# A change to a kernel

A Trainium2 kernel in raw Bass. Each change is traced through the code before it is run; then its result is given, and at the end why.

## The inputs

From the reference program:

~~~python
kernel_name = 'mk_dlrm_tower_d1_rec_r8_03b613'
~~~

The reference program's inputs, by name, type and shape:

~~~text
r_dense_proj: float32 [2048, 128]
ids: int32 [2048, 26]
tbl_0: float32 [12500, 128]
tbl_1: float32 [12500, 128]
tbl_2: float32 [125000, 128]
tbl_3: float32 [1000, 128]
tbl_4: float32 [12500, 128]
tbl_5: float32 [12500, 128]
tbl_6: float32 [12500, 128]
tbl_7: float32 [1250, 128]
tbl_8: float32 [12500, 128]
tbl_9: float32 [1250, 128]
tbl_10: float32 [1250, 128]
tbl_11: float32 [12500, 128]
tbl_12: float32 [1000, 128]
tbl_13: float32 [1000, 128]
tbl_14: float32 [1000, 128]
tbl_15: float32 [1250, 128]
tbl_16: float32 [1000, 128]
tbl_17: float32 [1000, 128]
tbl_18: float32 [1000, 128]
tbl_19: float32 [1000, 128]
tbl_20: float32 [1000, 128]
tbl_21: float32 [1250, 128]
tbl_22: float32 [1250, 128]
tbl_23: float32 [1250, 128]
tbl_24: float32 [12500, 128]
tbl_25: float32 [1250, 128]
W_top1: float32 [607, 512]
b_top1: float32 [512]
W_top2: float32 [512, 256]
b_top2: float32 [256]
W_top3: float32 [256, 1]
~~~

## The kernel

This version passes the check below. Lines that stand in the diff are not repeated here, as marked.

~~~python
import concourse.bass as bass
from concourse import mybir
from contextlib import ExitStack
P = 128
TABLE_ROWS = [12500, 12500, 125000, 1000, 12500, 12500, 12500, 1250, 12500, 1250, 1250, 12500, 1000,
              1000, 1000, 1250, 1000, 1000, 1000, 1000, 1000, 1250, 1250, 1250, 12500, 1250]
BATCH, D, H1, H2 = 2048, 128, 512, 256
FEATURES = len(TABLE_ROWS)
VECS = FEATURES + 1
TILES = BATCH // P
PAIRS = TILES // 2
COLS = 2 * P
HC1, HC2 = H1 // P, H2 // P
STEPS = [([4, 13, 14], 8), ([15, 17, 18], 8), ([19, 20, 21], 8), ([26], 10)]
SEL_P = 125
NSEL = sum(len(fs) for fs, _ in STEPS)
STEP_AT = [sum(len(fs) for fs, _ in STEPS[:q]) for q in range(len(STEPS))]
WIDEST = max(len(fs) for fs, _ in STEPS)
# ... lines 19 to 26 stand in the diff
SLOT_OF_GROUP = [sum(len(g) for g in GROUPS[:k]) for k in range(NGROUPS)]
ORDER = [0] + [f for fs, _ in STEPS for f in fs] + [f for g in GROUPS for f in g]
assert sorted(ORDER) == list(range(VECS))
SEL_POS, GATHER_POS = 1, 1 + NSEL
N_PER = VECS - 1
RECTANGLES = [[(0, 8, 11, 27)],
              [(8, 17, 17, 27), (0, 4, 4, 11), (0, 3, 1, 4)],
              [(17, 22, 22, 27), (8, 12, 12, 17), (4, 8, 8, 11), (4, 7, 5, 8), (8, 11, 9, 12),
               (12, 16, 13, 17), (17, 21, 18, 22), (22, 26, 23, 27)]]
PLACED = []
CHUNK_SIZES = []
for _k, _rectangles in enumerate(RECTANGLES):
    _row = 0
    for _n0, _n1, _m0, _m1 in _rectangles:
        PLACED.append((_k, _row, (_n0, _n1, _m0, _m1)))
# ... lines 42 to 49 stand in the diff
UNIT_USES = HC1 + HC2 + 1
LAST_USES = (PAIRS - 1) * UNIT_USES
DENSE_SLOTS = 3
def pair_row(n, m):
    return D + n * N_PER - n * (n - 1) // 2 + (m - n - 1)
def weight_rows():
    for k, row, (n0, n1, m0, m1) in PLACED:
        for n in range(n0, n1):
# ... lines 58 to 117 stand in the diff
    f32, f32r, i32 = mybir.dt.float32, mybir.dt.float32r, mybir.dt.int32
    ALU = mybir.AluOpType
    ACT = mybir.ActivationFunctionType
    ctx = ExitStack()
    with ctx:
        def sb(name, shape, dt=f32):
            return ctx.enter_context(nc.sbuf_tensor(name, shape, dt))
        def bank(name):
            return ctx.enter_context(nc.psum_tensor(name, [P, 512], f32))
        def sem(name):
            return ctx.enter_context(nc.semaphore(name))
        ident = sb("ident", [P, P])
# ... lines 130 to 136 stand in the diff
        gathered = sb("gathered", [P, 2, NGATHER, D])
        dense = sb("dense", [P, DENSE_SLOTS, COLS])
        vecs = sb("vecs", [P, VEC_SLOTS, P, VECS])
        products_all = sb("products", [P, N_PER, P])
        packed = sb("packed", [P, NPAIRCHUNKS, COLS])
        packed_hi = sb("packed_hi", [P, NPAIRCHUNKS, COLS], f32r)
        packed_lo = sb("packed_lo", [P, NPAIRCHUNKS, COLS], f32r)
        w1_hi = sb("w1_hi", [P, NPAIRCHUNKS, H1], f32r)
        w1_lo = sb("w1_lo", [P, NPAIRCHUNKS, H1], f32r)
        w1_dense = sb("w1_dense", [P, H1])
        w2_sb = sb("w2_sb", [P, HC1, H2])
        small = sb("small", [P, HC1 + 2 * HC2])
# ... lines 149 to 156 stand in the diff
        w1_tail = packed[:, 0:H1 // COLS, :].rearrange("p c b -> p (c b)")
        bank_s = [bank(f"bank_s{k}") for k in range(4)]
        bank_m = bank("bank_m")
        bank_t = bank("bank_t")
        bank_g = [bank(f"bank_g{k}") for k in range(2)]
        s_ident0, s_ident, s_iota, s_rows = sem("s_ident0"), sem("s_ident"), sem("s_iota"), sem("s_rows")
        s_ids, s_small, s_w1d, s_w1p, s_w2 = sem("s_ids"), sem("s_small"), sem("s_w1d"), sem("s_w1p"), sem("s_w2")
        s_raw = [sem(f"s_raw{k}") for k in range(NSEL)]
        s_hi, s_lo = sem("s_hi"), sem("s_lo")
        s_w1_hi, s_w1_lo, s_w1sum = sem("s_w1_hi"), sem("s_w1_lo"), sem("s_w1sum")
        s_spread = [sem(f"s_spread{k}") for k in range(SPREAD_SLOTS)]
        s_dense = [sem(f"s_dense{k}") for k in range(DENSE_SLOTS)]
        s_gath = [[sem(f"s_gath{s}_{g}") for g in range(NGROUPS)] for s in range(2)]
# ... lines 170 to 187 stand in the diff
            f = [f for fs, _ in STEPS for f in fs][k]
# ... lines 189 to 194 stand in the diff
            return products_all[32 * (t % 2):32 * (t % 2) + N_PER, :, :]
        def pack_part(engine, t, n):
            k, row, (n0, n1, m0, m1) = PLACED[n]
# ... lines 198 to 211 stand in the diff
            def load_dense(i):
                if i >= DENSE_SLOTS:
                    sp.wait_ge(s_mlp, use_of(i - DENSE_SLOTS, HC1 - 1) + 1)
                sp.dma_start(dense[:, i % DENSE_SLOTS, :], dense_t[:, i * COLS:(i + 1) * COLS]) \
                    .then_inc(s_dense[i % DENSE_SLOTS], 16)
            def pack(t):
                sp.wait_ge(s_g_act, 2 * t + 2)
# ... lines 219 to 234 stand in the diff
            sp.dma_start(small[:, :], small_cols).then_inc(s_small, 16)
            load_dense(1)
            sp.wait_ge(s_lo, 9)
            sp.dma_start(w1_raw, w1_pairs).then_inc(s_w1p, 16)
            for t in range(TILES):
                pack(t)
                if t % 2 == 1 and t // 2 + 2 < PAIRS:
                    load_dense(t // 2 + 2)
            sp.wait_ge(s_m_act, use_of(PAIRS - 1, UNIT_USES - 1) + 1)
            sp.dma_start(out.rearrange("(p t) o -> p (t o)", t=TILES), y[:, :]).then_inc(s_out, 16)
            sp.wait_ge(s_out, 16)
        @block.gpsimd
        def _(pool):
            pool.memset(ident[:, :], 0.0).then_inc(s_ident0, 1)
            pool.iota(row8_i[:, :], pattern=[[1, 8]], base=0, channel_multiplier=8).then_inc(s_iota, 1)
            pool.iota(row10_i[:, :], pattern=[[1, 10]], base=0, channel_multiplier=10).then_inc(s_iota, 1)
            pool.wait_ge(s_ident0, 1)
            pool.affine_select(out=ident[:, :], in_=ident[:, :], compare_op=ALU.not_equal, fill=1.0,
                               base=0, pattern=[[-1, P]], channel_multiplier=1).then_inc(s_ident, 1)
            pool.wait_ge(s_ids, 16)
            for t in range(TILES):
                for g, features in enumerate(GROUPS):
                    if t >= 2:
                        pool.wait_ge(s_t, (t - 2) * NGROUPS + g + 1)
                    for j, f in enumerate(features):
                        pool.indirect_dma_start(
                            out=gathered[:, t % 2, SLOT_OF_GROUP[g] + j, :], out_offset=None, in_=tables[f - 1][:, :],
                            in_offset=bass.IndirectOffsetOnAxis(ap=ids_all[:, t, f - 1:f], axis=0)) \
                            .then_inc(s_gath[t % 2][g], 16)
            pool.wait_ge(s_g_act, 2 * TILES)
            pool.wait_ge(s_g_dve, 2 * TILES)
            for n in LAST_BY_POOL:
# ... lines 267 to 286 stand in the diff
                                                start=part is hi and c == 0 and at == 0,
                                                stop=part is lo and c == chunks - 1, skip_group_check=True)
                last.then_inc(s_sel, 1)
            def group(t, g):
                u = t * NGROUPS + g
                if u == 0:
                    pe.wait_ge(s_ident, 1)
                if u >= 1:
                    pe.wait_ge(s_t_act, u)
                n = len(GROUPS[g])
                pe.wait_ge(s_gath[t % 2][g], 16 * n * (t // 2 + 1))
                for j in range(n):
                    last = nc.tensor.transpose(bank_t[:, j * P:(j + 1) * P],
                                               gathered[:, t % 2, SLOT_OF_GROUP[g] + j, :], ident[:, :])
                last.then_inc(s_t, 1)
            def multiply(t, piece):
                i, s = divmod(t, 2)
# ... lines 304 to 310 stand in the diff
                for r in rows:
                    for j in range(4):
                        b = h * 64 + j * GRAM_ROWS + r
                        last = nc.tensor.matmul(bank_g[h][32 * j:32 * j + N_PER, r * N_PER:(r + 1) * N_PER],
                                                vecs[:, t % VEC_SLOTS, b, 0:N_PER], vecs[:, t % VEC_SLOTS, b, 1:VECS],
                                                start=True, stop=True)
# ... lines 317 to 324 stand in the diff
                    dense_part(unit, c)
            def hidden1_part(unit, c):
                use = use_of(unit, c)
                dst = mlp_bank(use)[:, 0:COLS]
                if c == 0:
                    if unit == 0:
                        pe.wait_ge(s_w1sum, 1)
                        pe.wait_ge(s_w1_lo, 1)
# ... lines 333 to 344 stand in the diff
                if unit == 0 and c == 0:
                    pe.wait_ge(s_w2, 16)
                if c > 0:
                    pe.wait_ge(s_m_act, use if use < LAST_USES else use - 3)
                for k in range(HC1):
                    if c == 0:
                        pe.wait_ge(s_m_act, use if use < LAST_USES else use_of(unit, k) + 1)
                    last = nc.tensor.matmul(mlp_bank(use)[:, 0:COLS], w2_sb[:, k, c * P:(c + 1) * P],
                                            hidden1[:, k, :], start=k == 0, stop=k == HC1 - 1)
                last.then_inc(s_mlp, 1)
            def out_part(unit):
                use = use_of(unit, UNIT_USES - 1)
                if unit == 0:
                    pe.wait_ge(s_small, 16)
                pe.wait_ge(s_m_act, use)
                for s in range(COLS // P):
                    for k in range(HC2):
                        last = nc.tensor.matmul(mlp_bank(use)[:, s:s + 1], hidden2[:, k, s * P:(s + 1) * P],
                                                small[:, HC1 + HC2 + k:HC1 + HC2 + k + 1], start=k == 0, stop=k == HC2 - 1)
                last.then_inc(s_mlp, 1)
            for step in PLAN:
                if step[0] == "select":
                    select(*step[1:])
                elif step[0] == "group":
                    group(*step[1:])
                elif step[0] == "products":
                    multiply(*step[1:])
                elif step[0] == "dense":
                    last_dense(*step[1:])
                elif step[0] == "hidden1":
                    hidden1_part(*step[1:])
                elif step[0] == "hidden2":
                    hidden2_part(*step[1:])
                elif step[0] == "out":
                    out_part(*step[1:])
        @block.scalar
        def _(act):
            def store(dst, src):
                return nc.scalar.activation(dst, src, ACT.Copy)
            def split_table(k):
# ... lines 385 to 402 stand in the diff
                    j += run
                last.then_inc(s_ev, 1)
            def store_group(t, g):
                i, s = divmod(t, 2)
                u = t * NGROUPS + g
                n, pos = len(GROUPS[g]), GATHER_POS + SLOT_OF_GROUP[g]
                act.wait_ge(s_t, u + 1)
                if g == 0:
                    if t >= VEC_SLOTS:
                        act.wait_ge(s_g, 2 * (t - VEC_SLOTS) + 2)
                    act.wait_ge(s_dense[i % DENSE_SLOTS], 16 * (i // DENSE_SLOTS + 1))
                    store(vecs[:, t % VEC_SLOTS, :, 0], dense[:, i % DENSE_SLOTS, s * P:(s + 1) * P])
                store(vecs[:, t % VEC_SLOTS, :, pos:pos + n].rearrange("p b n -> p n b"),
                      bank_t[:, 0:n * P].rearrange("p (n b) -> p n b", n=n)).then_inc(s_t_act, 1)
# ... lines 417 to 424 stand in the diff
                for j in (0, 1):
                    b = h * 64 + j * GRAM_ROWS
                    last = store(products(t)[:, :, b:b + GRAM_ROWS],
# ... lines 428 to 447 stand in the diff
                    last = store(packed_hi[0:rows, k, :], packed[0:rows, k, :])
                last.then_inc(s_packed_hi, 1)
            def relu(use, dst, col):
                act.wait_ge(s_mlp, use + 1)
                nc.scalar.activation(dst, mlp_bank(use)[:, 0:COLS], ACT.Relu, bias=small[:, col:col + 1]).then_inc(s_m_act, 1)
            def hidden_part(unit, k):
                if unit == 0 and k == 0:
                    act.wait_ge(s_small, 16)
                    act.wait_ge(s_lo, NSEL)
                relu(use_of(unit, k), hidden[:, k, :], k)
            def out_part(unit):
                use = use_of(unit, UNIT_USES - 1)
                act.wait_ge(s_mlp, use + 1)
                store(y[:, 2 * unit:2 * unit + 2], mlp_bank(use)[:, 0:2]).then_inc(s_m_act, 1)
            for step in PLAN:
                if step[0] == "evict":
                    evict(*step[1:])
                elif step[0] == "group":
# ... lines 466 to 473 stand in the diff
                    split_table(*step[1:])
                elif step[0] == "w1":
                    act.wait_ge(s_w1p, 16)
                    store(w1_hi[:, :, :], w1_raw).then_inc(s_w1_hi, 1)
                elif step[0] == "split":
                    split(*step[1:])
                elif step[0] == "hidden1":
                    hidden_part(*step[1:])
                elif step[0] == "hidden2":
                    hidden_part(step[1], HC1 + step[2])
                elif step[0] == "out":
                    out_part(*step[1:])
        @block.vector
        def _(dve):
            dve.wait_ge(s_iota, 2)
            nc.vector.tensor_copy(row8[:, :], row8_i[:, :])
            nc.vector.tensor_copy(row10[:, :], row10_i[:, :]).then_inc(s_rows, 1)
            dve.wait_ge(s_rows, 1)
            def split_table(k):
                hi, lo, raw, _ = table_of(k)
                dve.wait_ge(s_hi, k + 1)
# ... lines 495 to 518 stand in the diff
                    last = nc.vector.tensor_copy(products(t)[:, :, b:b + GRAM_ROWS],
                                                 bank_g[h][32 * j:32 * j + N_PER, 0:GRAM_ROWS * N_PER]
                                                 .rearrange("p (r m) -> p m r", r=GRAM_ROWS))
                last.then_inc(s_g_dve, 1)
            def split(unit):
                dve.wait_ge(s_packed_hi, unit + 1)
                for k, rows in enumerate(CHUNK_SIZES):
                    last = nc.vector.tensor_tensor(packed_lo[0:rows, k, :], packed[0:rows, k, :],
                                                   packed_hi[0:rows, k, :].bitcast(f32), ALU.subtract)
                last.then_inc(s_packed_lo, 1)
            def split_weights():
                dve.wait_ge(s_w1d, 32)
                nc.vector.tensor_tensor(w1_dense[:, :], w1_dense[:, :], w1_tail, ALU.add).then_inc(s_w1sum, 1)
                dve.wait_ge(s_w1_hi, 1)
                nc.vector.tensor_tensor(w1_lo[:, :, :], w1_raw, w1_hi[:, :, :].bitcast(f32), ALU.subtract) \
# ... lines 534 to 541 stand in the diff
                    for number in range(HOT_SLOTS):
                        build(number)
                elif step[0] == "w1":
                    split_weights()
                elif step[0] == "copy":
                    store_products(*step[1:])
                elif step[0] == "split":
                    split(*step[1:])
def kernel(**inputs):
    import numpy as np
    from concourse import bacc
    from concourse.bass_utils import run_bass_kernel_spmd
    nc = bacc.Bacc("TRN2", target_bir_lowering=False, num_devices=1, dynamic_dma_scratch_size=4096)
    arrays, aps = {}, {}
    def give(name, a):
        a = np.ascontiguousarray(a)
        arrays[f"in_{name}"] = a
        aps[name] = nc.dram_tensor(f"in_{name}", a.shape, mybir.dt.from_np(a.dtype), kind="ExternalInput").ap()
        return aps[name]
    ids = np.asarray(inputs["ids"]).reshape(P, TILES, FEATURES)
    columns = ids.transpose(2, 1, 0)
    selected = [f - 1 for fs, _ in STEPS for f in fs]
    ids_select = columns[selected].reshape(NSEL, PAIRS, COLS).transpose(1, 0, 2)
    dense_t = np.asarray(inputs["r_dense_proj"]).reshape(P, TILES, D).transpose(2, 1, 0).reshape(D, BATCH)
    w1 = np.asarray(inputs["W_top1"])
    w1_pairs = np.zeros((P, NPAIRCHUNKS, H1), w1.dtype)
    for k, row, at in weight_rows():
        w1_pairs[row, k] = w1[at]
    small = np.concatenate([np.asarray(inputs["b_top1"]).reshape(HC1, P), np.asarray(inputs["b_top2"]).reshape(HC2, P),
                            np.asarray(inputs["W_top3"]).reshape(HC2, P)]).T
    tables = [give(f"tbl_{f}", inputs[f"tbl_{f}"]) for f in range(FEATURES)]
    out = nc.dram_tensor("out_y", (BATCH, 1), mybir.dt.float32, kind="ExternalOutput").ap()
    dlrm_tower(nc, give("dense_t", dense_t), give("ids_gather", ids), give("ids_select", ids_select), tables,
               give("w1_pairs", w1_pairs), give("w1_dense", w1[0:D]), give("w1_tail", w1[D + VECS * N_PER // 2:]),
               give("w2", np.asarray(inputs["W_top2"]).reshape(HC1, P, H2).transpose(1, 0, 2)), give("small", small), out)
    r = run_bass_kernel_spmd(nc, [arrays], core_ids=[0])
    return r.results[0]["out_y"]
~~~

## The check

Each version is built for the chip and then run in the instruction-level simulator with its race detector on. The run must end, and the outputs must be finite and agree with the reference within bounds. A version can fail by a data race, a semaphore race, a deadlock, NaN or inf, wrong values, a read of memory that it has not written, or a refusal by the build. The simulator fills memory that was never written with NaN and refuses most reads of bytes that still belong to an earlier tile.

## Change 1, to the kernel above

~~~diff
--- before.py
+++ after.py
@@ -19,8 +19,11 @@
 SPREAD_PITCH = COLS + 4
 SPREAD_SLOTS = 2
 HOT_SLOTS = 3
-PAIR_CHUNKS = sum(n for _, n in STEPS)
-CHUNK_AT = [sum(n for _, n in STEPS[:q]) for q in range(len(STEPS))]
+SELECTIONS = [(0, 0), (1, 0), (0, 1), (1, 1), (0, 2), (0, 3), (1, 2), (1, 3)]
+FAST_STEPS = len(SELECTIONS)
+SELECTIONS += [(i, q) for i in range(2, BATCH // COLS) for q in range(len(STEPS))]
+CHUNKS_BEFORE = [sum(STEPS[q][1] for _, q in SELECTIONS[:u]) for u in range(len(SELECTIONS) + 1)]
+STAGES = 3
 GROUPS = [[1, 2, 3, 5], [6, 7, 8, 9], [10, 11, 12, 16], [22, 23, 24, 25]]
 NGROUPS = len(GROUPS)
 NGATHER = sum(len(g) for g in GROUPS)
@@ -42,8 +45,8 @@
         _row += (_n1 - _n0) * (_m1 - _m0)
     CHUNK_SIZES.append(_row)
 NPAIRCHUNKS = len(CHUNK_SIZES)
-BY_SP, BY_ACT = (0, 1, 4, 5, 6, 7, 8, 9), (2, 3, 10, 11)
 LAST_BY_SP, LAST_BY_ACT, LAST_BY_POOL = (0, 1, 4, 5), (2, 3, 10, 11), (6, 7, 8, 9)
+PACK = 16 * len(PLACED)
 GRAM_ROWS = 16
 PIECES, PIECE_ROWS = 8, 4
 VEC_SLOTS = 4
@@ -58,60 +61,64 @@
             for m in range(max(m0, n + 1), m1):
                 a, b = sorted((ORDER[n], ORDER[m]))
                 yield k, row + (n - n0) * (m1 - m0) + (m - m0), pair_row(a, b)
-def weave(chunks, others):
-    out = [step for at, steps in others if at < 0 for step in steps]
-    n = -1
-    for step in chunks:
-        out.append(step)
-        if step[0] == "select":
-            n += 1
-            out += [other for at, others_there in others if at == n for other in others_there]
-    return out
+def step_of(i, q):
+    return SELECTIONS.index((i, q))
 def chunks_of(i, q):
-    out = [("select", i, q, c) for c in range(STEPS[q][1])]
-    u = i * len(STEPS) + q + SPREAD_SLOTS
-    return out[:6] + ([("spread", u)] if u < PAIRS * len(STEPS) else []) + out[6:]
-def evictions(i, q):
-    return [("evict", i, q, 0), ("evict", i, q, 1)]
-def products_of(t, at):
-    return [(at + p, [("products", t, p)] + ([("copy", t, p // 4)] if p % 4 == 3 else []) + ([("pack", t)] if p == 7 else []))
-            for p in range(PIECES)]
+    u = step_of(i, q)
+    out = [("select", u, c) for c in range(STEPS[q][1])]
+    more = [("spread", u + SPREAD_SLOTS)] if u + SPREAD_SLOTS < len(SELECTIONS) else []
+    return out[:6] + more + out[6:] + [("evict", u, 0), ("evict", u, 1)]
+def products_of(t, g):
+    out = [("products", t, 2 * g), ("products", t, 2 * g + 1)]
+    return out + ([("copy", t, g // 2)] if g % 2 else [])
+def clump(t, g):
+    before, after = [], []
+    i, second = divmod(t, 2)
+    if t == TILES - 1:
+        before = {1: [("split", i - 1), ("hidden1", i - 1, 0), ("hidden1", i - 1, 1)],
+                  2: [("hidden1", i - 1, 2), ("hidden1", i - 1, 3)]}.get(g, [])
+        after = {0: [("hidden2", i - 2, 1), ("out", i - 2)], 2: [("hidden2", i - 1, 0)],
+                 3: [("hidden2", i - 1, 1), ("out", i - 1)]}.get(g, [])
+    elif second and i >= 1:
+        before = {3: [("split", i - 1), ("hidden1", i - 1, 0)]}.get(g, [])
+    if second and 2 <= i < PAIRS - 1:
+        after = {0: [("hidden2", i - 2, 1)], 1: [("out", i - 2)]}.get(g, [])
+    if not second and i >= 2:
+        before = {0: [("hidden1", i - 2, 1)], 1: [("hidden1", i - 2, 2)], 2: [("hidden1", i - 2, 3)]}.get(g, [])
+        after = {3: [("hidden2", i - 2, 0)]}.get(g, [])
+    return before + [("group", t, g)] + (products_of(t - 1, g) if t else []) + after
 def plan():
+    def weave(chunks, clumps):
+        out, n = [], 0
+        for step in chunks:
+            out.append(step)
+            if step[0] == "select":
+                n += 1
+                out += clumps.get(n, [])
+        return out
     out = [("table", k) for k in range(3)] + [("lead",)]
-    out += weave(chunks_of(0, 0), [(1, [("table", 3)]), (4, [("table", 4)]), (7, [("table", 5)])]) + evictions(0, 0)
-    out += weave(chunks_of(0, 1), [(1, [("table", 6)]), (4, [("table", 7)]), (7, [("table", 8)])]) + evictions(0, 1)
-    for i in range(PAIRS):
-        a, b, last = 2 * i, 2 * i + 1, i == PAIRS - 1
-        others = products_of(b - 2, 0) if i else [(2, [("table", 9)]), (17, [("w1",)])]
-        others += [(3, [("group", a, 0)]), (7, evictions(i, 2) + [("group", a, 1)]), (12, [("group", a, 2)]),
-                   (16, [("group", a, 3)])]
-        if i >= 2:
-            others += [(1, [("hidden1", i - 2, 2)]), (5, [("hidden1", i - 2, 3)]), (9, [("hidden2", i - 2, 0)]),
-                       (11, [("hidden2", i - 2, 1)]), (14, [("out", i - 2)])]
-        out += weave(chunks_of(i, 2) + chunks_of(i, 3), others) + evictions(i, 3)
-        if last:
-            break
-        others = products_of(a, 1)
-        others += [(3, [("group", b, 0)]), (6, [("group", b, 1)]), (7, evictions(i + 1, 0)), (10, [("group", b, 2)]),
-                   (14, [("group", b, 3)])]
-        if i >= 1:
-            others += [(4, [("split", i - 1)]), (9, [("hidden1", i - 1, 0)]), (13, [("hidden1", i - 1, 1)])]
-        out += weave(chunks_of(i + 1, 0) + chunks_of(i + 1, 1), others) + evictions(i + 1, 1)
-    out += [("group", b, 0), ("split", PAIRS - 2)]
-    out += [step for _, steps in products_of(a, 0) for step in steps]
-    out += [("hidden1", PAIRS - 2, 0), ("group", b, 1)]
-    out += [("hidden1", PAIRS - 2, c) for c in (1, 2, 3)]
-    out += [("hidden2", PAIRS - 2, 0), ("group", b, 2), ("hidden2", PAIRS - 2, 1), ("out", PAIRS - 2)]
-    out += [("group", b, 3), ("dense", PAIRS - 1)]
-    out += [step for _, steps in products_of(b, 0) for step in steps] + [("split", PAIRS - 1)]
+    out += weave(chunks_of(0, 0) + chunks_of(1, 0),
+                 {3: [("table", 3)], 7: [("table", 4)], 11: [("table", 5)], 16: [("table", 6)]})
+    out += weave(chunks_of(0, 1) + chunks_of(1, 1),
+                 {3: [("table", 7)], 4: clump(0, 0), 7: [("table", 8)], 8: clump(0, 1), 11: [("table", 9)],
+                  12: clump(0, 2), 15: clump(0, 3)})
+    out += chunks_of(0, 2) + chunks_of(0, 3) + [("w1",)]
+    out += weave(chunks_of(1, 2) + chunks_of(1, 3), {1: clump(1, 0), 6: clump(1, 1), 11: clump(1, 2), 17: clump(1, 3)})
+    for g in range(NGROUPS):
+        out += clump(2, g)
+    for i in range(2, PAIRS):
+        out += weave(chunks_of(i, 0) + chunks_of(i, 1), {4 * g + 4: clump(2 * i - 1, g) for g in range(NGROUPS)})
+        out += weave(chunks_of(i, 2) + chunks_of(i, 3), {at: clump(2 * i, g) for g, at in enumerate((4, 8, 13, 17))})
+    for g in range(NGROUPS):
+        out += clump(TILES - 1, g)
+    out += [("dense", PAIRS - 1)] + [step for g in range(NGROUPS) for step in products_of(TILES - 1, g)]
+    out += [("split", PAIRS - 1)]
     out += [("hidden1", PAIRS - 1, c) for c in range(HC1)] + [("hidden2", PAIRS - 1, c) for c in range(HC2)]
     return out + [("out", PAIRS - 1)]
 PLAN = plan()
 EVICTS = [step[1:] for step in PLAN if step[0] == "evict"]
-def evicted(i, q, s):
-    return EVICTS.index((i, q, s)) + 1
-def chunks_before(i, q):
-    return i * PAIR_CHUNKS + CHUNK_AT[q]
+def evicted(u, s):
+    return EVICTS.index((u, s)) + 1
 def use_of(unit, k):
     return unit * UNIT_USES + k
 def dlrm_tower(nc, dense_t, ids_gather, ids_select, tables, w1_pairs, w1_dense_rows, w1_tail_rows, w2, small_cols, out):
@@ -130,7 +137,7 @@
         row8_i, row10_i = sb("row8_i", [P, 8], i32), sb("row10_i", [P, 10], i32)
         row8, row10 = sb("row8", [P, 8]), sb("row10", [P, 10])
         ids_all = sb("ids_all", [P, TILES, FEATURES], i32)
-        spread = sb("spread", [P, SPREAD_SLOTS, WIDEST, SPREAD_PITCH], i32)
+        spread = sb("spread", [P, SPREAD_SLOTS, WIDEST * SPREAD_PITCH], i32)
         onehot = sb("onehot", [P, HOT_SLOTS, WIDEST * COLS], f32r)
         hi8, lo8 = sb("hi8", [P, 9, 8 * D], f32r), sb("lo8", [P, 9, 8 * D], f32r)
         hi10, lo10 = sb("hi10", [P, 10 * D], f32r), sb("lo10", [P, 10 * D], f32r)
@@ -149,8 +156,8 @@
         hidden = sb("hidden", [P, HC1 + HC2, COLS])
         hidden1, hidden2 = hidden[:, 0:HC1, :], hidden[:, HC1:HC1 + HC2, :]
         y = sb("y", [P, TILES])
-        raw8_a = vecs[:, 2:4, :, :].rearrange("p s b n -> p (s b n)")[:, 0:6 * 8 * D].rearrange("p (k d) -> p k d", k=6)
-        raw8_b = products_all[:, :, :].rearrange("p m b -> p (m b)")[:, 0:3 * 8 * D].rearrange("p (k d) -> p k d", k=3)
+        stage = products_all[:, :, :].rearrange("p m b -> p (m b)")[:, 0:STAGES * 8 * D] \
+            .rearrange("p (k d) -> p k d", k=STAGES)
         raw10 = hidden[:, :, :].rearrange("p c b -> p (c b)")[:, 0:10 * D]
         w1_raw = products_all[:, :, :].rearrange("p m b -> p (m b)")[:, 0:NPAIRCHUNKS * H1] \
             .rearrange("p (k n) -> p k n", n=H1)
@@ -170,18 +177,18 @@
         s_onehot, s_sel, s_ev = sem("s_onehot"), sem("s_sel"), sem("s_ev")
         s_t, s_t_act = sem("s_t"), sem("s_t_act")
         s_g, s_g_act, s_g_dve = sem("s_g"), sem("s_g_act"), sem("s_g_dve")
-        s_pack, s_pack_act = [sem(f"s_pack{s}") for s in range(2)], [sem(f"s_pack_act{s}") for s in range(2)]
-        s_pack_pool = sem("s_pack_pool")
+        s_pack = [sem(f"s_pack{s}") for s in range(2)]
+        s_pack_act, s_pack_pool = sem("s_pack_act"), sem("s_pack_pool")
         s_packed_hi, s_packed_lo = sem("s_packed_hi"), sem("s_packed_lo")
         s_mlp, s_m_act = sem("s_mlp"), sem("s_m_act")
         s_out = sem("s_out")
         block = ctx.enter_context(nc.Block())
         def table_of(k):
             if k < 9:
-                return hi8[:, k, :], lo8[:, k, :], (raw8_a[:, k, :] if k < 6 else raw8_b[:, k - 6, :]), 8
+                return hi8[:, k, :], lo8[:, k, :], stage[:, k % STAGES, :], 8
             return hi10[:, :], lo10[:, :], raw10, 10
-        def selected_bank(q, j):
-            return bank_s[2 * (q % 2) + j // 2], (j % 2) * COLS
+        def selected_bank(u, j):
+            return bank_s[2 * (u % 2) + j // 2], (j % 2) * COLS
         def mlp_bank(use):
             return bank_m if use < LAST_USES else bank_s[(use - LAST_USES) % 4]
         def load_table(engine, k):
@@ -189,6 +196,8 @@
             _, _, raw, chunks = table_of(k)
             src = tables[f - 1].rearrange("(p c) d -> p (c d)", c=chunks)
             lead = SEL_P // 16 * 16
+            if STAGES <= k < 9:
+                engine.wait_ge(s_lo, k - STAGES + 1)
             engine.dma_start(raw[0:lead, :], src[0:lead, :]).then_inc(s_raw[k], 16)
             engine.dma_start(raw[lead:SEL_P, :], src[lead:SEL_P, :]).then_inc(s_raw[k], 16)
         def products(t):
@@ -198,14 +207,17 @@
             s = t % 2
             return engine.dma_start(packed[row:row + (n1 - n0) * (m1 - m0), k, s * P:(s + 1) * P],
                                     products(t)[n0:n1, m0 - 1:m1 - 1, :])
+        def ids_of(u, partitions):
+            n = len(STEPS[SELECTIONS[u][1]][0])
+            slot = spread[0:partitions, u % SPREAD_SLOTS, :]
+            pitch = COLS if u < FAST_STEPS else SPREAD_PITCH
+            return slot[:, 0:n * pitch].rearrange("p (n b) -> p n b", n=n)[:, :, 0:COLS]
         def load_spread(engine, u):
-            i, q = divmod(u, len(STEPS))
+            i, q = SELECTIONS[u]
             n = len(STEPS[q][0])
             if u >= SPREAD_SLOTS:
-                pi, pq = divmod(u - SPREAD_SLOTS, len(STEPS))
-                engine.wait_ge(s_onehot, chunks_before(pi, pq) + STEPS[pq][1])
-            engine.dma_start(spread[:, u % SPREAD_SLOTS, 0:n, 0:COLS],
-                             ids_select[i:i + 1, STEP_AT[q]:STEP_AT[q] + n, :].to_broadcast([P, n, COLS])) \
+                engine.wait_ge(s_onehot, CHUNKS_BEFORE[u - SPREAD_SLOTS + 1])
+            engine.dma_start(ids_of(u, P), ids_select[i:i + 1, STEP_AT[q]:STEP_AT[q] + n, :].to_broadcast([P, n, COLS])) \
                 .then_inc(s_spread[u % SPREAD_SLOTS], 16)
         @block.sync
         def _(sp):
@@ -219,16 +231,16 @@
                 sp.wait_ge(s_g_dve, 2 * t + 2)
                 if t >= 2 and t % 2 == 0:
                     sp.wait_ge(s_packed_lo, t // 2)
-                for n in BY_SP if t < TILES - 1 else LAST_BY_SP:
+                for n in range(len(PLACED)) if t < TILES - 1 else LAST_BY_SP:
                     pack_part(sp, t, n).then_inc(s_pack[t % 2], 16)
             sp.dma_start(ids_all[:, :, :], ids_gather).then_inc(s_ids, 16)
-            for q in range(3):
-                if q < 2:
-                    load_spread(sp, q)
-                for k in range(3 * q, 3 * q + 3):
-                    load_table(sp, k)
-            load_table(sp, 9)
+            load_spread(sp, 0)
+            for k in range(3):
+                load_table(sp, k)
+            load_spread(sp, 1)
             load_dense(0)
+            for k in range(3, 10):
+                load_table(sp, k)
             sp.dma_start(w1_dense[:, :], w1_dense_rows).then_inc(s_w1d, 16)
             sp.dma_start(w1_tail, w1_tail_rows).then_inc(s_w1d, 16)
             sp.dma_start(w2_sb[:, :, :], w2).then_inc(s_w2, 16)
@@ -267,20 +279,20 @@
                 pack_part(pool, TILES - 1, n).then_inc(s_pack_pool, 16)
         @block.tensor
         def _(pe):
-            def select(i, q, c):
+            def select(u, c):
+                i, q = SELECTIONS[u]
                 features, chunks = STEPS[q]
                 if c == 0:
-                    if i > 0 or q >= 2:
-                        before = (i, q - 2) if q >= 2 else (i - 1, q + 2)
-                        pe.wait_ge(s_ev, evicted(*before, 1))
+                    if u >= 2:
+                        pe.wait_ge(s_ev, evicted(u - 2, 1))
                     if i == 0:
                         pe.wait_ge(s_hi, STEP_AT[q] + len(features))
                         pe.wait_ge(s_lo, STEP_AT[q] + len(features))
-                number = chunks_before(i, q) + c
+                number = CHUNKS_BEFORE[u] + c
                 pe.wait_ge(s_onehot, number + 1)
                 for j in range(len(features)):
                     hi, lo, _, _ = table_of(STEP_AT[q] + j)
-                    dst, at = selected_bank(q, j)
+                    dst, at = selected_bank(u, j)
                     for part in (hi, lo):
                         last = nc.tensor.matmul(dst[:, at:at + COLS], part[0:SEL_P, c * D:(c + 1) * D],
                                                 onehot[0:SEL_P, number % HOT_SLOTS, j * COLS:(j + 1) * COLS],
@@ -304,7 +316,7 @@
                 h, rows = piece // 4, range(piece % 4 * PIECE_ROWS, (piece % 4 + 1) * PIECE_ROWS)
                 if piece == 0:
                     pe.wait_ge(s_t_act, (t + 1) * NGROUPS)
-                    pe.wait_ge(s_ev, evicted(i, 3, s))
+                    pe.wait_ge(s_ev, evicted(step_of(i, len(STEPS) - 1), s))
                 if piece % 4 == 0 and t >= 1:
                     pe.wait_ge(s_g_act, 2 * t + h - 1)
                     pe.wait_ge(s_g_dve, 2 * t + h - 1)
@@ -317,8 +329,9 @@
                 if piece % 4 == 3:
                     last.then_inc(s_g, 1)
             def dense_part(unit, c):
-                nc.tensor.matmul(mlp_bank(use_of(unit, c))[:, 0:COLS], w1_dense[:, c * P:(c + 1) * P],
-                                 dense[:, unit % DENSE_SLOTS, :], start=True, stop=False)
+                first = use_of(unit, c) >= LAST_USES
+                return nc.tensor.matmul(mlp_bank(use_of(unit, c))[:, 0:COLS], w1_dense[:, c * P:(c + 1) * P],
+                                        dense[:, unit % DENSE_SLOTS, :], start=first, stop=not first)
             def last_dense(unit):
                 pe.wait_ge(s_ev, len(EVICTS))
                 for c in range(HC1):
@@ -333,12 +346,13 @@
                     pe.wait_ge(s_packed_lo, unit + 1)
                 if 0 < use < LAST_USES:
                     pe.wait_ge(s_m_act, use)
-                if use < LAST_USES:
-                    dense_part(unit, c)
                 for k, rows in enumerate(CHUNK_SIZES):
                     for n, (w, x) in enumerate(((w1_hi, packed_hi), (w1_lo, packed_hi), (w1_hi, packed_lo))):
                         last = nc.tensor.matmul(dst, w[0:rows, k, c * P:(c + 1) * P], x[0:rows, k, :],
-                                                start=False, stop=k == NPAIRCHUNKS - 1 and n == 2)
+                                                start=use < LAST_USES and k == 0 and n == 0,
+                                                stop=use >= LAST_USES and k == NPAIRCHUNKS - 1 and n == 2)
+                if use < LAST_USES:
+                    last = dense_part(unit, c)
                 last.then_inc(s_mlp, 1)
             def hidden2_part(unit, c):
                 use = use_of(unit, HC1 + c)
@@ -385,18 +399,17 @@
                 hi, _, raw, _ = table_of(k)
                 act.wait_ge(s_raw[k], 32)
                 store(hi[0:SEL_P, :], raw[0:SEL_P, :]).then_inc(s_hi, 1)
-            def evict(i, q, s):
-                act.wait_ge(s_sel, chunks_before(i, q) + STEPS[q][1])
+            def evict(u, s):
+                i, q = SELECTIONS[u]
+                act.wait_ge(s_sel, CHUNKS_BEFORE[u + 1])
                 t = 2 * i + s
-                if i == 1:
-                    act.wait_ge(s_lo, NSEL)
-                elif i > 1:
+                if t >= VEC_SLOTS:
                     act.wait_ge(s_g, 2 * (t - VEC_SLOTS) + 2)
                 n = len(STEPS[q][0])
                 pos = SEL_POS + STEP_AT[q]
                 j = 0
                 while j < n:
-                    src, at = selected_bank(q, j)
+                    src, at = selected_bank(u, j)
                     run = min(n - j, 2 - at // COLS)
                     last = store(vecs[:, t % VEC_SLOTS, :, pos + j:pos + j + run].rearrange("p b n -> p n b"),
                                  src[:, at:at + run * COLS].rearrange("p (n b) -> p n b", n=run)[:, :, s * P:(s + 1) * P])
@@ -417,8 +430,7 @@
             def store_products(t, h):
                 if h == 0:
                     if t > 1:
-                        act.wait_ge(s_pack[t % 2], 16 * len(BY_SP) * (t // 2))
-                        act.wait_ge(s_pack_act[t % 2], 16 * len(BY_ACT) * (t // 2))
+                        act.wait_ge(s_pack[t % 2], PACK * (t // 2))
                     elif t == 0:
                         act.wait_ge(s_w1_lo, 1)
                 act.wait_ge(s_g, 2 * t + h + 1)
@@ -428,20 +440,21 @@
                                  bank_g[h][32 * j:32 * j + N_PER, 0:GRAM_ROWS * N_PER]
                                  .rearrange("p (r m) -> p m r", r=GRAM_ROWS))
                 last.then_inc(s_g_act, 1)
-            def pack(t):
-                act.wait_ge(s_g_act, 2 * t + 2)
-                act.wait_ge(s_g_dve, 2 * t + 2)
-                if t >= 2 and t % 2 == 0:
-                    act.wait_ge(s_packed_lo, t // 2)
-                for n in BY_ACT if t < TILES - 1 else LAST_BY_ACT:
-                    pack_part(act, t, n).then_inc(s_pack_act[t % 2], 16)
+            def pack_last():
+                t = TILES - 1
+                act.wait_ge(s_g_act, 2 * TILES)
+                act.wait_ge(s_g_dve, 2 * TILES)
+                for n in LAST_BY_ACT:
+                    pack_part(act, t, n).then_inc(s_pack_act, 16)
             def split(unit):
-                if unit == PAIRS - 1:
+                act.wait_ge(s_pack[0], PACK * (unit + 1))
+                if unit < PAIRS - 1:
+                    act.wait_ge(s_pack[1], PACK * (unit + 1))
+                else:
+                    pack_last()
+                    act.wait_ge(s_pack[1], PACK * unit + 16 * len(LAST_BY_SP))
+                    act.wait_ge(s_pack_act, 16 * len(LAST_BY_ACT))
                     act.wait_ge(s_pack_pool, 16 * len(LAST_BY_POOL))
-                for s in range(2):
-                    last = unit == PAIRS - 1 and s == 1
-                    act.wait_ge(s_pack[s], 16 * (len(BY_SP) * unit + len(LAST_BY_SP if last else BY_SP)))
-                    act.wait_ge(s_pack_act[s], 16 * (len(BY_ACT) * unit + len(LAST_BY_ACT if last else BY_ACT)))
                 if unit > 0:
                     act.wait_ge(s_mlp, use_of(unit - 1, HC1 - 1) + 1)
                 for k, rows in enumerate(CHUNK_SIZES):
@@ -466,8 +479,6 @@
                     store_group(*step[1:])
                 elif step[0] == "copy":
                     store_products(*step[1:])
-                elif step[0] == "pack":
-                    pack(*step[1:])
                 elif step[0] == "spread":
                     load_spread(act, *step[1:])
                 elif step[0] == "table":
@@ -495,24 +506,22 @@
                 nc.vector.tensor_tensor(lo[0:SEL_P, :], raw[0:SEL_P, :], hi[0:SEL_P, :].bitcast(f32),
                                         ALU.subtract).then_inc(s_lo, 1)
             def build(number):
-                if number >= PAIRS * PAIR_CHUNKS:
+                if number >= CHUNKS_BEFORE[-1]:
                     return
-                i, rest = divmod(number, PAIR_CHUNKS)
-                q = max(q for q in range(len(STEPS)) if CHUNK_AT[q] <= rest)
-                c, u, n = rest - CHUNK_AT[q], i * len(STEPS) + q, len(STEPS[q][0])
+                u = max(u for u in range(len(SELECTIONS)) if CHUNKS_BEFORE[u] <= number)
+                c, chunks, n = number - CHUNKS_BEFORE[u], STEPS[SELECTIONS[u][1]][1], len(STEPS[SELECTIONS[u][1]][0])
                 if c == 0:
                     dve.wait_ge(s_spread[u % SPREAD_SLOTS], 16 * (u // SPREAD_SLOTS + 1))
                 if number >= HOT_SLOTS:
                     dve.wait_ge(s_sel, number - HOT_SLOTS + 1)
-                rows = row8 if STEPS[q][1] == 8 else row10
+                rows = row8 if chunks == 8 else row10
                 nc.vector.tensor_scalar(
                     onehot[0:SEL_P, number % HOT_SLOTS, 0:n * COLS].rearrange("p (k b) -> p k b", k=n),
-                    spread[0:SEL_P, u % SPREAD_SLOTS, 0:n, 0:COLS],
+                    ids_of(u, SEL_P),
                     rows[0:SEL_P, c:c + 1], None, ALU.is_equal).then_inc(s_onehot, 1)
             def store_products(t, h):
                 if h == 0 and t > 1:
-                    dve.wait_ge(s_pack[t % 2], 16 * len(BY_SP) * (t // 2))
-                    dve.wait_ge(s_pack_act[t % 2], 16 * len(BY_ACT) * (t // 2))
+                    dve.wait_ge(s_pack[t % 2], PACK * (t // 2))
                 dve.wait_ge(s_g, 2 * t + h + 1)
                 for j in (2, 3):
                     b = h * 64 + j * GRAM_ROWS
@@ -534,8 +543,8 @@
                     .then_inc(s_w1_lo, 1)
             for step in PLAN:
                 if step[0] == "select":
-                    i, q, c = step[1:]
-                    build(chunks_before(i, q) + c + HOT_SLOTS)
+                    u, c = step[1:]
+                    build(CHUNKS_BEFORE[u] + c + HOT_SLOTS)
                 elif step[0] == "table":
                     split_table(*step[1:])
                 elif step[0] == "lead":
~~~

### Trace

1. The diff, hunk by hunk.
- Constants: `SELECTIONS`, `CHUNKS_BEFORE`, `STAGES` and `PACK` come in; the chunk constants, `BY_SP` and `BY_ACT` go.
- `plan()`, `clump`, `chunks_of`, `products_of` rewritten: the step order of PE, ACT and DVE.
- `spread` becomes flat per slot, with `ids_of` giving pitch COLS or COLS+4.
- Raw tables 0..8 move to three `stage` slots in `products_all`; `load_table` waits `s_lo`.
- `s_pack_act` becomes one semaphore; SP packs all tiles, ACT only its part of tile 15.
- `load_spread`, `select`, `evict` and `build` are indexed by u.
- SP prologue reordered; `dense_part` moves to the end of a hidden1 group.
- `evict` loses its `s_lo` wait; pack waits are recounted.

2. Selection order. `SELECTIONS` starts (0,0),(1,0),(0,1),(1,1),(0,2),(0,3),(1,2),(1,3), then four per pair. `plan()` emits `chunks_of` in exactly that order. `CHUNKS_BEFORE` is 0, 8, 16, 24, 32, 40, 50, 58, 68, so PE's `number` and DVE's `build(CHUNKS_BEFORE[u] + c + HOT_SLOTS)` advance together by one.

3. Stage capacity and reuse. A stage is 8*128 = 1024 floats, three are 3072, and a `products_all` row is 26*128 = 3328, so it fits. Can table 3 overwrite table 0 while it is read? `engine.wait_ge(s_lo, k - STAGES + 1)` asks `s_lo` >= 1, which follows DVE's subtract, itself after `dve.wait_ge(s_hi, k + 1)`, so ACT's read is finished too. Table 8 waits for 6. `w1_raw` lands on the same bytes after `sp.wait_ge(s_lo, 9)`.

4. Can the table chain deadlock? SP issues spread 0, tables 0 to 2, spread 1, dense 0, then tables 3 to 9. Table splits sit at n = 3, 7, 11, 16 of the first weave (tables 3 to 6) and 3, 7, 11 of the second (7 to 9). PE's u=2 needs `s_hi`, `s_lo` >= 6, met by table 5 at n=11 before it; u=4 needs 9 and u=5 needs 10, both from the second weave. Each SP wait concerns a table already loaded.

5. Spread slots. ACT's `spread(2)`, after chunk 5 of u=0, waits `s_onehot` >= 8. Build 7 is issued by DVE at chunk 4 and needs only `s_sel` >= 5, so this is reached. For a ten-chunk step the last build stands at chunk 6, after the spread step in plan order. PE's select 6 has no ACT wait (only `c == 0` has), and anything woven after chunk 5 precedes the spread. No cycle. The wait orders the overwrite after every read of the slot. For n=3 the pitched view takes 3*260 elements, the slot's whole width. Each `s_spread` threshold has one load in flight, because the next load follows all builds of the previous.

6. PSUM selection banks. `selected_bank(u, j)` uses banks 0/1 or 2/3 by u%2, and `pe.wait_ge(s_ev, evicted(u - 2, 1))` guards the reuse. ACT evicts u straight after its chunks, before u+2 starts. PE writing u+1 and ACT reading u are in different banks.

7. `vecs`: the deleted `s_lo` wait in `evict` protected `raw8_a`, which no longer lies there. Tiles 0 to 3 take the four slots fresh. Tile 4 waits `s_g` >= 2: products(0) stands in clump(1,*), earlier. Tile 5 waits 4: products(1) is in clump(2,*), emitted before chunks (2,0). In general products(2i-3) is in clump(2i-2), before chunks of pair i.

8. Products and `bank_g`. `multiply` waits `s_t_act` >= 4(t+1) and the step-3 eviction of its pair. products(0) at clump(1,0) follows chunks (0,3); products(2) in clump(3,*) follows (1,3). Copies come at g=1 (h=0) and g=3 (h=1), after pieces 3 and 7.

9. `w1_raw` and `products_all`. ("w1",) precedes clump(1,0), the first with products. ACT's t=0 copy waits `s_w1_lo`; DVE's own subtract of `w1_raw` waited `s_w1_hi`, and DVE's t=0 copy waits `s_g` >= 1, which PE raises only after its selects have waited for `s_onehot` increments of builds that DVE issues after that subtract. Does pack(0) overwrite `w1_tail` in `packed` too soon? SP waits `s_g_dve` >= 2; DVE is strict FIFO by the Trainium skill's tensor-engine page, and `s_w1sum`'s add stands before those copies, whose `s_g` wait also lies downstream. ACT's `s_w1_lo` wait supports the same order. Closed.

10. Pack counts. `PLACED` has 1+3+8 = 12 parts, so `PACK` = 192. Tile 2's copy waits `s_pack[0]` >= 192, tile 4's 384. pack(t) is issued only after its copies, so no later pack can fill that count. The Trainium skill's DMA page warns that DMAs in flight sharing a semaphore fill each other's counts; here all twelve of a tile are awaited together. `split(u)` waits 192(u+1) on both; pack(2u+2) waits `s_packed_lo` >= u+1, after that split, so it cannot contribute, and pack(2u+3) follows it on SP.

11. The last tile. `s_pack[0]` wants 8*192; `s_pack[1]` wants 7*192 + 64, for seven full odd tiles and SP's four parts. ACT's four and Pool's four have their own counts of 64. May ACT's parts overwrite `packed` columns that DVE still reads for split(6)? ACT first waits all of pack(14), which SP issued after `s_packed_lo` >= 7. Ordered.

12. SP, split and MLP cycle. split(0) is in clump(3,3), needing pack(1), copied in clump(2,*). copy(4) in clump(5,1) waits pack(2), which needs split(0), earlier. load_dense(3), after pack(3), waits hidden1(0,3) at clump(4,2), while pack(3) itself needs clump(4,3). A middle trip: load_dense(5) after pack(7) waits hidden1(2,3) at clump(8,2). The last, load_dense(7), waits hidden1(4,3) at clump(12,2). All earlier in plan order. split(6) at clump(15,1) needs pack(13) and hidden1(5,3) of clump(14,2).

13. Use order in `bank_m`. Unit 0: hidden1 at (3,3), (4,0), (4,1), (4,2); hidden2 at (4,3), (5,0); out at (5,1); unit 1 starts at (5,3). Unit 5 ends at (15,0), unit 6 runs (15,1) to (15,3). Uses stay consecutive, matching every `s_m_act` and `s_mlp` count. ACT's relu steps use the same plan.

14. Accumulation flags. For `use < LAST_USES` the first f32r matmul has start True and M = 128, covering all partitions and 256 columns; the Trainium skill's PSUM page says later matmuls without it add. `dense_part` then has start False, stop True, and its return value carries `s_mlp`, so load_dense's guard covers its read. For the last unit, `last_dense` starts four separate banks after all evictions, and the stop is on the final f32r matmul.

15. Names. `raw10` in `hidden` is still guarded by `act.wait_ge(s_lo, NSEL)`. `pack`'s ACT branch and its uses are gone together. The shape of `spread` keeps its bytes; one semaphore fewer is used. Some lines around `last_dense` and the packed wait are left out but unchanged.

16. Weighing. No fault was met. The riskiest new access is the stage reload over `products_all`, closed by `engine.wait_ge(s_lo, k - STAGES + 1)`; the next is the rewritten plan's cross-engine order, which the hand trips found acyclic. The forecast is a pass, with the residue of risk in that order.

Verdict before the run: it passes the check (chance of passing: 86 in 100).

### Result

The version passed the check. It also gave the right result on a Trainium2 chip.

## Why change 1 passed

A near version deadlocked:

~~~text
DeadlockException: Deadlock detected!
simulate(): machine quiescent with 47 timeline(s) still parked — deadlock:
  core 0 I-1161: parked on SemWait { wait: SyncWait { sync_type: semaphore, id: 143, ant_name: Some("s_g_act"), wait_mode: sem_ge_imm, wait_value: Some(32), wait_reg: None }, receive_overhead_ns: 8 }
  core 0 I-304: parked on SemWait { wait: SyncWait { sync_type: semaphore, id: 143, ant_name: Some("s_g_act"), wait_mode: sem_ge_imm, wait_value: Some(30), wait_reg: None }, receive_overhead_ns: 0 }
[cut]
~~~

From that version to this one:

~~~diff
--- before.py
+++ after.py
@@ -78,9 +78,10 @@
         before = {1: [("split", i - 1), ("hidden1", i - 1, 0), ("hidden1", i - 1, 1)],
                   2: [("hidden1", i - 1, 2), ("hidden1", i - 1, 3)]}.get(g, [])
-        after = {2: [("hidden2", i - 1, 0)], 3: [("hidden2", i - 1, 1), ("out", i - 1)]}.get(g, [])
+        after = {0: [("hidden2", i - 2, 1), ("out", i - 2)], 2: [("hidden2", i - 1, 0)],
+                 3: [("hidden2", i - 1, 1), ("out", i - 1)]}.get(g, [])
     elif second and i >= 1:
         before = {3: [("split", i - 1), ("hidden1", i - 1, 0)]}.get(g, [])
-    if second and i >= 2 and t < TILES:
-        after = after + {0: [("hidden2", i - 2, 1)], 1: [("out", i - 2)]}.get(g, [])
+    if second and 2 <= i < PAIRS - 1:
+        after = {0: [("hidden2", i - 2, 1)], 1: [("out", i - 2)]}.get(g, [])
     if not second and i >= 2:
         before = {0: [("hidden1", i - 2, 1)], 1: [("hidden1", i - 2, 2)], 2: [("hidden1", i - 2, 3)]}.get(g, [])
~~~

The place most easily broken is the order of uses in clump(15). A unit has `UNIT_USES` = 4+2+1 = 7 uses, so `out` of unit 5 is use 41 and `hidden1` (6,0) is use 42. The PE code runs `pe.wait_ge(s_m_act, use)` for 42, and ACT raises `s_m_act` to 42 only after storing the output of use 41.

The plan must therefore put `out` of unit 5 before `hidden1` of unit 6. The line `after = {0: [("hidden2", i - 2, 1), ("out", i - 2)], ...` does so: both come in g=0, while `hidden1` (6,0) comes in `before` of g=1.

The near version added `{0: [("hidden2", i - 2, 1)], 1: [("out", i - 2)]}` for t=15 too, because `t < TILES` is always true there. `out` of unit 5 then followed `hidden1` (6,0), and PE waited for an increment that needs its own later instruction. Products of tile 14 past piece 1 never ran, so `s_g_act` stayed at 28.

The message shows waits on `s_g_act` for 30 and 32: likely SP's `pack` of tile 14 and Pool's `2 * TILES` wait. The PE wait is not in the printed part. The deciding rule, in-order issue against counted uses, comes from the code.

The trace in hindsight. Step 13 decided it: "Unit 5 ends at (15,0), unit 6 runs (15,1) to (15,3)" is exactly the order that the near version broke. It gave positions without stating the consequence, use 42 waiting on use 41.

Step 6 is false in "ACT evicts u straight after its chunks": `weave` puts a clump placed at the last select, such as `8: clump(0, 1)`, before the evicts. Its conclusion stands, as the evicts still precede the chunks of u+2.

Step 15 is false in "left out but unchanged": the kernel and the diff together print every line of `last_dense` and the `s_packed_lo` wait, so nothing there had to be assumed. The result settles step 16's doubt about cross-engine order, in the simulator and in the reported chip run.

To carry over. When a rewritten plan shares one bank through counted uses, list the uses in emitted order through the special last trip, and check that each use's predecessor is emitted before it.
